# A change to a kernel

A Trainium2 kernel in Tile for eight cores. Each change is traced through the code before it is run; then its result is given, and at the end why.

## The inputs

From the reference program:

~~~python
kernel_name = 'mk_recurrent_d1_jaxref_r8_2ecb94'
~~~

The reference program's inputs, by name, type and shape, before any split over the cores:

~~~text
L0_attn_hidden_states: bfloat16 [8, 512, 256]
L0_attn_q_a_w: bfloat16 [192, 256]
L0_attn_q_a_ln_w: bfloat16 [192]
L0_attn_q_b_w: bfloat16 [3072, 192]
L0_attn_kv_a_w: bfloat16 [128, 256]
L0_attn_kv_a_ln_w: bfloat16 [64]
L0_attn_kv_b_w: bfloat16 [4096, 64]
L0_attn_o_w: bfloat16 [256, 2048]
L0_ffn_w1: bfloat16 [8, 256, 1024]
L0_ffn_b1: bfloat16 [8, 1024]
L0_ffn_w2: bfloat16 [8, 1024, 256]
L0_ffn_b2: bfloat16 [8, 256]
~~~

## The kernel

This version passes the check below.

~~~python
import ml_dtypes
import numpy as np
import concourse.bass as bass
from concourse import mybir
G8 = [list(range(8))]
CORES = ("core_a", "core_b", "hbm")
BF = mybir.dt.bfloat16
FH = mybir.dt.float16
F32 = mybir.dt.float32
ACT = mybir.ActivationFunctionType
ALU = mybir.AluOpType
AX = mybir.AxisListType
NEG = -1.0e30
def input_shard_spec():
    return {
        "L0_attn_hidden_states": (CORES, None, None),
        "L0_attn_q_b_w": (CORES, None),
        "L0_attn_kv_b_w": (CORES, None),
        "L0_attn_o_w": (None, CORES),
        "L0_ffn_w1": (CORES, None, None),
        "L0_ffn_b1": (CORES, None),
        "L0_ffn_w2": (CORES, None, None),
        "L0_ffn_b2": (CORES, None),
    }
def _tables():
    inv = 1.0 / 10000.0 ** (np.arange(0, 64, 2, dtype=np.float64) / 64)
    ang = np.outer(inv, np.arange(512))
    return np.concatenate([np.tile(np.cos(ang), (4, 1)), np.tile(np.sin(ang), (4, 1))], 1).astype(np.float16)
def _merge(*lists):
    keyed = [((k + 0.5) / len(l), i, k, f) for i, l in enumerate(lists) for k, f in enumerate(l)]
    for _, _, _, f in sorted(keyed, key=lambda e: e[:3]):
        f()
def kernel(tc, ins, outs):
    nc = tc.nc
    with (
        tc.sbuf_pool(name="sb", bufs=1) as sb,
        tc.sbuf_pool(name="wk", bufs=2) as wk,
        tc.psum_pool(name="pg", bufs=2) as pg,
        tc.psum_pool(name="pst", bufs=3) as pst,
        tc.psum_pool(name="po", bufs=2) as po,
        tc.manual_schedule(),
    ):
        _body(tc, nc, ins, outs[0], sb, wk, pg, pst, po)
def _body(tc, nc, ins, out, sb, wk, pg, pst, po):
    x = ins["L0_attn_hidden_states"]
    qaw, qln, qbw = ins["L0_attn_q_a_w"], ins["L0_attn_q_a_ln_w"], ins["L0_attn_q_b_w"]
    kvaw, kvln, kvbw = ins["L0_attn_kv_a_w"], ins["L0_attn_kv_a_ln_w"], ins["L0_attn_kv_b_w"]
    ow = ins["L0_attn_o_w"]
    w1, b1, w2, b2 = ins["L0_ffn_w1"], ins["L0_ffn_b1"], ins["L0_ffn_w2"], ins["L0_ffn_b2"]
    V, S, T, P = nc.vector, nc.scalar, nc.tensor, nc.gpsimd
    const = nc.inline_tensor(_tables(), name="consts")
    g_send = nc.dram_tensor("g_send", [8, 64 * 256], BF)
    g_recv = nc.dram_tensor("g_recv", [8, 64 * 256], BF)
    xs = sb.tile([128, 4, 256], BF, name="xs")
    qb_n = sb.tile([128, 2, 192], BF, name="qb_n")
    qb_r = sb.tile([128, 192], BF, name="qb_r")
    kvb = sb.tile([128, 4, 64], BF, name="kvb")
    owt = sb.tile([128, 2, 256], BF, name="owt")
    qa = sb.tile([128, 2, 256], BF, name="qa")
    kva = sb.tile([128, 256], BF, name="kva")
    vec = sb.tile([16, 128], BF, name="vec")
    b2z = sb.tile([128, 256], BF, name="b2z")
    w1t = sb.tile([128, 2, 1024], BF, name="w1t")
    w2t = sb.tile([128, 8, 256], BF, name="w2t")
    cs = sb.tile([128, 1024], FH, name="cs")
    cos, sin = cs[:, 0:512], cs[:, 512:1024]
    epsln = sb.tile([128, 1], F32, name="epsln")
    epsrm = sb.tile([128, 1], F32, name="epsrm")
    lnsc = sb.tile([128, 1], F32, name="lnsc")
    identB = sb.tile([128, 128], BF, name="identB")
    ident = sb.tile([128, 128], FH, name="identH")
    mask = sb.tile([128, 512], BF, name="mask")
    row0 = sb.tile([128, 128], BF, name="row0")
    onec = sb.tile([128, 2], BF, name="onec")
    o64 = sb.tile([128, 128], BF, name="o64")
    EWa = sb.tile([128, 8, 256], FH, name="EWa")
    EWb = sb.tile([128, 8, 256], FH, name="EWb")
    EWo = sb.tile([128, 8, 256], FH, name="EWo")
    S.preload_act_table_set("natural_log_exp_and_others")
    V.memset(identB[:], 1.0)
    V.memset(b2z[:], 0.0)
    V.memset(epsln[:], 1e-5)
    V.memset(epsrm[:], 1e-6)
    V.memset(lnsc[:], float(-0.5 * np.log(192.0)))
    V.memset(mask[:], 0.0)
    V.memset(onec[:], 1.0)
    V.memset(onec[64:128, 1:2], 0.0)
    V.memset(o64[:], 1.0 / 64)
    V.memset(o64[64:128, :], 0.0)
    V.memset(row0[:], 0.0)
    V.memset(row0[0:1, :], 1.0)
    P.affine_select(identB[:], identB[:], [[-1, 128]], ALU.is_equal, 0.0, base=0, channel_multiplier=1)
    P.tensor_copy(ident[:], identB[:])
    P.memset(EWb[64:128, :, :], 0.0)
    P.affine_select(mask[:, 384:512], mask[:, 384:512], [[-1, 128]], ALU.is_ge, NEG, base=0, channel_multiplier=1)
    xv = x[0].rearrange("(t p) f -> p t f", p=128)
    qbv = qbw.rearrange("(h d) q -> h d q", h=2)
    nc.sync.dma_start(out=xs[:, 0:2, :], in_=xv[:, 0:2, :])
    nc.scalar.dma_start(out=qb_n[:], in_=qbv[:, 0:128, :].rearrange("h d q -> d h q"))
    nc.sync.dma_start(out=xs[:, 2:4, :], in_=xv[:, 2:4, :])
    nc.scalar.dma_start(out=kvb[:], in_=kvbw.rearrange("(s d) c -> d s c", d=128))
    nc.sync.dma_start(out=qb_r[0:64, :], in_=qbv[0, 128:192, :])
    nc.scalar.dma_start(out=qa[:, 0, :], in_=qaw[0:128, :])
    nc.sync.dma_start(out=qb_r[64:128, :], in_=qbv[1, 128:192, :])
    nc.sync.dma_start(out=qa[0:64, 1, :], in_=qaw[128:192, :])
    nc.sync.dma_start(out=vec[8:11, 0:64], in_=qln.rearrange("(a b) -> a b", a=3))
    nc.sync.dma_start(out=vec[11:12, 0:64], in_=kvln[:].unsqueeze(0))
    nc.sync.dma_start(out=kva[:], in_=kvaw[:, :])
    nc.sync.dma_start(out=vec[0:8, :], in_=b1[0].rearrange("(a b) -> a b", a=8))
    nc.sync.dma_start(out=cs[:], in_=const[:, :])
    nc.sync.dma_start(out=w1t[:], in_=w1[0].rearrange("(c p) f -> p c f", p=128))
    nc.sync.dma_start(out=b2z[0:1, :], in_=b2[0:1, :])
    nc.sync.dma_start(out=w2t[:], in_=w2[0].rearrange("(c p) f -> p c f", p=128))
    nc.sync.dma_start(out=owt[:], in_=ow.rearrange("(c p) d -> p c d", p=128))
    def warm(n):
        pd = pst.tile([128, 512], F32, name="s_d", tag="s")
        for _ in range(n):
            T.matmul(pd[:], lhsT=identB[:], rhs=mask[:], start=True, stop=True)
    xn = sb.tile([128, 4, 256], FH, name="xn")
    xT = sb.tile([128, 8, 2, 64], FH, name="xT")
    xF = sb.tile([128, 8, 2, 64], FH, name="xF")
    mv = sb.tile([128, 4, 2], F32, name="mv")
    rs = sb.tile([128, 4], F32, name="rs")
    st = sb.tile([128, 4, 6], F32, name="st")
    for t in range(4):
        V.bn_stats(st[:, t, :], xs[:, t, :])
    for t in range(4):
        V.bn_aggr(mv[:, t, :], st[:, t, :])
    S.activation(rs[:], mv[:, :, 1], ACT.Ln, bias=epsln[:])
    S.activation(rs[:], rs[:], ACT.Exp, scale=-0.5)
    WGa = sb.tile([128, 256], FH, name="WGa")
    WGb = sb.tile([64, 256], FH, name="WGb")
    WGo = sb.tile([128, 256], FH, name="WGo")
    warm(7)
    pw = pst.tile([128, 512], F32, name="s_w", tag="s")
    for h in range(2):
        T.matmul(pw[:, 64 * h : 64 * h + 64], lhsT=qb_n[:, h, 0:128], rhs=kvb[:, 2 * h, :], start=True, stop=True)
    for h in range(2):
        T.matmul(pw[0:64, 128 + 64 * h : 192 + 64 * h], lhsT=qb_n[:, h, 128:192], rhs=kvb[:, 2 * h, :], start=True, stop=True)
    pr = pg.tile([128, 1024], BF, name="gb", tag="g")
    T.transpose(pr[:, 0:128], qb_r[:, 0:128], identB[:])
    T.transpose(pr[0:64, 128:256], qb_r[:, 128:192], identB[:])
    pv = po.tile([128, 512], F32, name="o_v", tag="o")
    for half, col, src in ((0, 8, 8), (1, 8, 9), (0, 9, 10), (0, 10, 11)):
        T.matmul(pv[64 * half : 64 * half + 64, col : col + 1], lhsT=vec[0:12, 0:64], rhs=identB[0:12, src : src + 1], start=True, stop=True)
    vecT = sb.tile([128, 16], F32, name="vecT")
    V.tensor_copy(vecT[:, 8:9], pv[:, 8:9])
    V.tensor_copy(vecT[0:64, 9:11], pv[0:64, 9:11])
    for t in range(4):
        V.tensor_scalar(xn[:, t, :], xs[:, t, :], mv[:, t, 0:1], rs[:, t : t + 1], ALU.subtract, ALU.mult)
    for dst, w, src in ((WGa, vecT[:, 8:9], (pw[:, 0:128], pr[:, 0:128])), (WGb, vecT[0:64, 9:10], (pw[0:64, 128:256], pr[0:64, 128:256]))):
        S.activation(dst[:, 0:128], src[0], ACT.Copy, scale=w)
        S.activation(dst[:, 128:256].rearrange("p (a h j) -> p h a j", a=2, h=2), src[1].rearrange("p (h a j) -> p h a j", h=2, a=2), ACT.Copy, scale=w)
    qaT = sb.tile([128, 2, 256], FH, name="qaT")
    kvT = sb.tile([128, 2, 256], FH, name="kvT")
    pk = pg.tile([128, 1024], BF, name="gb5", tag="g")
    for c in range(2):
        T.transpose(pk[:, 512 + 192 * c : 512 + 192 * c + 128], qa[:, 0, 128 * c : 128 * c + 128], identB[:])
        T.transpose(pk[:, 512 + 192 * c + 128 : 512 + 192 * c + 192], qa[0:64, 1, 128 * c : 128 * c + 128], identB[0:64, 0:64])
    for c in range(2):
        T.transpose(pk[:, 128 * c : 128 * c + 128], kva[:, 128 * c : 128 * c + 128], identB[:])
    pqv = pk[:, 512:896].rearrange("p (c f) -> p c f", c=2)
    S.copy(qaT[:, :, 0:192], pqv)
    S.copy(qaT[:, :, 192:256], pqv[:, :, 128:192])
    warm(2)
    pxs = []
    for c in range(2):
        px = po.tile([128, 1024], FH, name="o_x", tag="o")
        pxs.append(px)
        for t in range(4):
            T.transpose(px[:, 128 * t : 128 * t + 128], xn[:, t, 128 * c : 128 * c + 128], ident[:])
    V.tensor_copy(xT[:, :, 0, :], pxs[0][:, 0:512].rearrange("p (s f) -> p s f", s=8))
    S.copy(xT[:, :, 1, :], pxs[1][:, 0:512].rearrange("p (s f) -> p s f", s=8))
    pkv = pk[:, 0:256].rearrange("p (c f) -> p c f", c=2)
    V.tensor_copy(kvT[:, :, 0:128], pkv)
    V.tensor_copy(kvT[:, :, 128:192], pkv[:, :, 0:64])
    V.tensor_scalar(kvT[:, :, 192:224], pkv[:, :, 96:128], -1.0, None, ALU.mult)
    V.tensor_copy(kvT[:, :, 224:256], pkv[:, :, 64:96])
    fold = "p s c f -> p s (c f)"
    gather = "R p f -> S p R f"
    with tc.collective(replica_groups=G8, shared_outs=[EWa[:], EWb[:], xF[:]], sems=2) as cc:
        r0, r1 = cc.sems
        n0 = cc.remote_dma_broadcast_einops(EWa[:], WGa[:], remote_sem=r0, repeat=gather)
        n0 += cc.remote_dma_broadcast_einops(EWb[0:64], WGb[:], remote_sem=r0, repeat=gather)
        n1 = cc.remote_dma_broadcast_einops(xF[:].rearrange(fold), xT[:].rearrange(fold), remote_sem=r1, rearrange="R p S f -> S p R f")
        cc.wait_inc(r0, n0, acquire=[EWa[:], EWb[:]])
        cc.wait_inc(r1, n1, acquire=[xF[:]])
    KT = sb.tile([128, 512], FH, name="KT")
    CV = sb.tile([128, 4, 66], FH, name="CV")
    cq = sb.tile([128, 2, 512], FH, name="cq")
    sqq = sb.tile([128, 2, 512], BF, name="sqq")
    pqq = [pst.tile([128, 512], F32, name="s_q", tag="s") for a in range(2)]
    pkk = [pst.tile([128, 512], F32, name="s_k", tag="s"), pst.tile([128, 512], F32, name="y_k", tag="y", bufs=1)]
    for a in range(2):
        for c in range(2):
            T.matmul(pqq[a][:], lhsT=qaT[:, c, 128 * a : 128 * a + 128], rhs=xT[:, :, c, :], start=c == 0, stop=c == 1)
    V.tensor_copy(cq[:, 0, :], pqq[0][:])
    S.copy(cq[:, 1, :], pqq[1][:])
    for i in range(2):
        for c in range(2):
            T.matmul(pkk[i][:], lhsT=kvT[:, c, 128 * i : 128 * i + 128], rhs=xT[:, :, c, :], start=c == 0, stop=c == 1)
    for a in range(2):
        V.tensor_tensor(sqq[:, a, :], cq[:, a, :], cq[:, a, :], ALU.mult)
    sqk = sb.tile([128, 512], BF, name="sqk")
    S.activation(sqk[:], pkk[0][:], ACT.Square)
    pss = po.tile([128, 512], F32, name="o_k", tag="o")
    T.matmul(pss[:], lhsT=o64[:], rhs=sqk[:], start=True, stop=True)
    psq = po.tile([128, 512], F32, name="o_q", tag="o")
    for t in range(4):
        for a in range(2):
            T.matmul(psq[:, t : t + 1], lhsT=sqq[:, a, 128 * t : 128 * t + 128], rhs=onec[:, a : a + 1], start=a == 0, stop=a == 1)
    T.matmul(psq[:, 8:16], lhsT=vec[0:8, :], rhs=identB[0:8, 0:8], start=True, stop=True)
    rk = wk.tile([128, 512], F32, name="rk")
    nrq = sb.tile([128, 4], F32, name="nrq")
    S.activation(rk[0:64, :], pss[0:64, :], ACT.Ln, bias=epsrm[0:64])
    S.activation(nrq[:], psq[:, 0:4], ACT.Ln, bias=epsrm[:], scale=1.0 / 192)
    S.activation(rk[0:64, :], rk[0:64, :], ACT.Exp, scale=-0.5)
    S.activation(nrq[:], nrq[:], ACT.Exp, scale=-0.5, bias=lnsc[:])
    V.tensor_copy(vecT[:, 0:8], psq[:, 8:16])
    tk = wk.tile([128, 2, 512], FH, name="tk")
    V.tensor_tensor(tk[64:128, 0, :], pkk[0][64:128, :], cos[64:128, :], ALU.mult)
    V.tensor_tensor(tk[64:128, 1, :], pkk[1][64:128, :], sin[64:128, :], ALU.mult)
    EWx = sb.tile([128, 2, 2, 8, 64], FH, name="EWx")
    for a, E in enumerate((EWa, EWb)):
        V.tensor_copy(EWx[:, a].rearrange("p k r f -> p r k f"), E[:, :, 128:256].rearrange("p r (k f) -> p r k f", k=2))
    V.tensor_tensor(KT[64:128, :], tk[64:128, 0, :], tk[64:128, 1, :], ALU.add)
    V.scalar_tensor_tensor(KT[0:64, :], pkk[0][0:64, :], vecT[0:64, 10:11], rk[0:64, :], ALU.mult, ALU.mult)
    V.tensor_scalar(nrq[:], nrq[:], -1.0, None, ALU.mult)
    V.memset(CV[:, :, 64:66], 1.0)
    def values():
        pcv = pg.tile([128, 4, 64], FH, name="gb8", tag="g")
        for j in range(4):
            T.transpose(pcv[:, j, :], KT[0:64, 128 * j : 128 * j + 128], ident[0:64, 0:64])
        V.tensor_copy(CV[:, :, 0:64], pcv[:])
    owT = sb.tile([128, 2, 256], BF, name="owT")
    def out_weights():
        pt = pg.tile([128, 1024], BF, name="gb2", tag="g")
        for h in range(2):
            for c in range(2):
                T.transpose(pt[:, 256 * h + 128 * c : 256 * h + 128 * c + 128], owt[:, c, 128 * h : 128 * h + 128], identB[:])
        V.tensor_copy(owT[:].rearrange("p a b -> p (a b)"), pt[:, 0:512])
    def out_weights2():
        pwo = pg.tile([128, 512], F32, name="gwo", tag="g")
        for h in range(2):
            T.matmul(pwo[64 * h : 64 * h + 64, 0:256], lhsT=kvb[:, 2 * h + 1, :], rhs=owT[:, h, :], start=True, stop=True)
        V.tensor_scalar(WGo[:], pwo[:, 0:256], 0.5, None, ALU.mult)
        with tc.collective(replica_groups=G8, shared_outs=[EWo[:]], sems=1) as cc:
            (r,) = cc.sems
            n = cc.remote_dma_broadcast_einops(EWo[:], WGo[:], remote_sem=r, repeat=gather)
            cc.wait_inc(r, n, acquire=[EWo[:]])
    hT = sb.tile([128, 8, 512], BF, name="hT")
    g2 = sb.tile([128, 4, 256], BF, name="g2")
    yt = sb.tile([128, 4, 256], BF, name="yt")
    gg = sb.tile([128, 4, 256], BF, name="gg")
    def ffn1(f):
        def go():
            ph = pg.tile([128, 512], F32, name="g_h", tag="g")
            for c in range(2):
                T.matmul(ph[:], lhsT=w1t[:, c, 128 * f : 128 * f + 128], rhs=xF[:, :, c, :], start=c == 0, stop=c == 1)
            S.activation(hT[:, f, :], ph[:], ACT.Gelu, bias=vecT[:, f : f + 1])
        return go
    def ffn2(k, i):
        def go():
            if i == 0:
                ffp[k] = pst.tile([128, 512], F32, name="y_f", tag="y", bufs=1)
            pf = ffp[k]
            pfi = pf[:, 256 * i : 256 * i + 256]
            T.matmul(pfi, lhsT=row0[:], rhs=b2z[:], start=True, stop=False)
            for f in range(8):
                T.matmul(pfi, lhsT=hT[:, f, 256 * k + 128 * i : 256 * k + 128 * i + 128], rhs=w2t[:, f, :], start=False, stop=f == 7)
            if i == 1:
                yk = yt[:, 2 * k : 2 * k + 2, :].rearrange("p a b -> p (a b)")
                S.activation(yk, pf[:], ACT.Tanh, scale=0.5)
                V.scalar_tensor_tensor(g2[:, 2 * k : 2 * k + 2, :].rearrange("p a b -> p (a b)"), yk, 1.0, pf[:], ALU.add, ALU.mult)
        return go
    ffp = {}
    def send_gate():
        nc.sync.dma_start(out=g_send[:, :].rearrange("(b s) (c f) -> (s c) b f", s=2, c=64), in_=g2[:])
        with tc.collective(replica_groups=G8, shared_outs=[g_recv[:, :]], sems=1) as cc:
            (r,) = cc.sems
            n = cc.remote_dma_broadcast_einops(
                g_recv[:, :].rearrange("s c -> (s c)"), g_send[:, :].rearrange("s c -> (s c)"),
                remote_sem=r, rearrange="R (S c) -> S (R c)")
            cc.wait_inc(r, n, acquire=[g_recv[:, :]])
    Q = sb.tile([128, 16, 512], FH, name="Q")
    ropes = [sb.tile([128, 2, 2, 512], FH, name="ropes%d" % k) for k in range(2)]
    def project(dst, w):
        for a in range(2):
            T.matmul(dst, lhsT=w(a), rhs=cq[:, a, :], start=a == 0, stop=a == 1)
    def rope(G):
        def go():
            ab = wk.tile([128, 2, 512], FH, name="ab")
            for k in range(2):
                pab = pst.tile([128, 512], F32, name="s_r", tag="s")
                project(pab[:], lambda a: EWx[:, a, k, 2 * G : 2 * G + 2, :].rearrange("p r f -> p (r f)"))
                S.copy(ab[:, k, :], pab[:])
            tt = wk.tile([128, 4, 512], FH, name="tt")
            o12 = ropes[G // 2][:, :, G % 2, :]
            V.tensor_tensor(tt[:, 0:2, :], ab[:], cos.unsqueeze(1).broadcast_to([128, 2, 512]), ALU.mult)
            V.tensor_tensor(tt[:, 2:4, :], ab[:], sin.unsqueeze(1).broadcast_to([128, 2, 512]), ALU.mult)
            V.tensor_tensor(o12[:, 0, :], tt[:, 0, :], tt[:, 3, :], ALU.subtract)
            V.tensor_tensor(o12[:, 1, :], tt[:, 1, :], tt[:, 2, :], ALU.add)
        return go
    def place(k2):
        def go():
            Qg = Q[:].rearrange("p (g h) q -> p g h q", h=4)
            for hh in range(4):
                for k in range(2):
                    nc.sync.dma_start(out=Qg[64 + 32 * k : 96 + 32 * k, 2 * k2 : 2 * k2 + 2, hh, :], in_=ropes[k2][32 * hh : 32 * hh + 32, k, :, :])
        return go
    def nope(G):
        def go():
            nT = wk.tile([128, 2, 512], FH, name="nT")
            for k in range(2):
                pn = pst.tile([128, 512], F32, name="s_n", tag="s")
                project(pn[:], lambda a: (EWa, EWb)[a][:, 2 * G + k, 0:128])
                if k == 0:
                    S.copy(nT[:, k, :], pn[:])
                else:
                    V.tensor_copy(nT[:, k, :], pn[:])
            Qv = Q[:, 4 * G : 4 * G + 4, :].rearrange("p (r h) q -> p r h q", h=2)
            for h in range(2):
                nc.sync.dma_start(out=Qv[0:64, :, h, :], in_=nT[64 * h : 64 * h + 64, :, :])
        return go
    items = [(t, h, 2 if t > 1 else 4) for t in (3, 2, 1, 0) for h in range(0, 16, 2 if t > 1 else 4)]
    sc, pr_, pts, os_, ots, ys_ = {}, {}, {}, {}, {}, {}
    def s_max(n):
        t, h0, nh = items[n]
        kn = 128 * (t + 1)
        neg = wk.tile([128, 1024], F32, name="neg", bufs=3)
        nm = wk.tile([128, 4], F32, name="nm", bufs=3)
        sc[n] = (neg, nm)
        per = {3: 1, 2: 1, 1: 2, 0: 4}[t]
        for i in range(0, nh, per):
            pS = pst.tile([128, 512], F32, name="s_s", tag="s")
            for k in range(per):
                T.matmul(pS[:, k * kn : k * kn + kn], lhsT=Q[:, h0 + i + k, 128 * t : 128 * t + 128], rhs=KT[:, 0:kn], start=True, stop=True)
            for k in range(per):
                V.tensor_tensor_reduce(neg[:, (i + k) * kn : (i + k) * kn + kn], pS[:, k * kn : k * kn + kn], mask[:, 512 - kn : 512], nrq[:, t : t + 1], 3.0e38, ALU.add, ALU.min, nm[:, i + k : i + k + 1])
    def s_exp(n):
        t, h0, nh = items[n]
        kn = 128 * (t + 1)
        neg, nm = sc.pop(n)
        pp = pr_[n] = wk.tile([128, 1024], FH, name="pp", bufs=3)
        for i in range(nh):
            S.activation(pp[:, i * kn : i * kn + kn], neg[:, i * kn : i * kn + kn], ACT.Exp, scale=-1.0, bias=nm[:, i : i + 1])
    def s_tr(n):
        t, h0, nh = items[n]
        pp = pr_.pop(n)
        w = nh * 128 * (t + 1)
        ptp = pg.tile([128, 1024], FH, name="g_t", tag="g")
        for j in range(0, w, 128):
            T.transpose(ptp[:, j : j + 128], pp[:, j : j + 128], ident[:])
        pt_ = pts[n] = wk.tile([128, 1024], FH, name="pt_", bufs=3)
        if n % 2 == 1:
            S.copy(pt_[:, 0:w], ptp[:, 0:w])
        else:
            V.tensor_copy(pt_[:, 0:w], ptp[:, 0:w])
    def s_pv(n):
        t, h0, nh = items[n]
        pt_ = pts.pop(n)
        if h0 % 4 == 0:
            os_[t, h0 // 4] = (po.tile([128, 4, 66], F32, name="o6", tag="o"), wk.tile([128, 4, 64], FH, name="O"), wk.tile([128, 4], F32, name="rc"))
        pO, O, rc = os_[t, h0 // 4]
        for i in range(nh):
            for j in range(t + 1):
                b = 128 * (i * (t + 1) + j)
                T.matmul(pO[:, h0 % 4 + i, :], lhsT=pt_[:, b : b + 128], rhs=CV[:, j, :], start=j == 0, stop=j == t)
        if (h0 + nh) % 4 == 0:
            V.reciprocal(rc[:], pO[:, :, 64])
            V.tensor_tensor(O[:], pO[:, :, 0:64], rc[:].unsqueeze(2).broadcast_to([128, 4, 64]), ALU.mult)
    def s_ot(n):
        t, h0, nh = items[n]
        if (h0 + nh) % 4:
            return
        O = os_.pop((t, h0 // 4))[1]
        OT = ots[n] = wk.tile([128, 2, 128], FH, name="OT", bufs=3)
        pOT = po.tile([128, 8, 128], FH, name="o7", tag="o")
        for r in range(2):
            T.transpose(pOT[:, r, :], O[:, 2 * r : 2 * r + 2, :].rearrange("p a c -> p (a c)"), ident[:])
        S.copy(OT[:], pOT[:, 0:2, :])
    def s_proj(n):
        t, h0, nh = items[n]
        if n not in ots:
            return
        OT = ots.pop(n)
        g = h0 // 4
        if g == 0:
            ys_[t] = pst.tile([128, 512], F32, name="y_y", tag="y", bufs=1)
        for r in range(2):
            T.matmul(ys_[t][:, 0:256], lhsT=OT[:, r, :], rhs=EWo[:, 2 * g + r, :], start=g == 0 and r == 0, stop=g == 3 and r == 1)
    def s_out(n):
        t, h0, nh = items[n]
        if h0 + nh < 16:
            return
        pY = ys_.pop(t)
        ys = wk.tile([128, 256], F32, name="ys")
        yo = sb.tile([128, 256], BF, name="yo%d" % t)
        V.tensor_tensor(ys[:], pY[:, 0:256], gg[:, t, :], ALU.mult)
        V.tensor_tensor(yo[:], ys[:], xs[:, t, :], ALU.add)
        ya = sb.tile([128, 8, 256], BF, name="ya%d" % t)
        with tc.collective(replica_groups=G8, shared_outs=[ya[:]], sems=1) as cc:
            (r_,) = cc.sems
            n_ = cc.remote_dma_broadcast_einops(ya[:], yo[:], remote_sem=r_, repeat=gather)
            cc.wait_inc(r_, n_, acquire=[ya[:]])
        nc.sync.dma_start(out=out[:, 128 * t : 128 * t + 128, :].rearrange("b p f -> p b f"), in_=ya[:])
    ffn1(0)()
    values()
    out_weights()
    _merge([ffn1(f) for f in range(1, 8)], [rope(0), nope(0), rope(1), place(0), nope(1), rope(2), nope(2), rope(3), place(1), nope(3)])
    out_weights2()
    N = len(items)
    fill = {0: ffn2(0, 0), 1: ffn2(0, 1), 2: ffn2(1, 0), 3: ffn2(1, 1), 4: send_gate}
    fill[5] = lambda: nc.sync.dma_start(out=gg[:], in_=g_recv[:, :].rearrange("(t s) (c f) -> (s c) t f", s=2, c=64))
    stages = [s_max, s_exp, s_tr, s_pv, s_ot, s_proj, s_out]
    for n in range(N + 6):
        for k in (0, 2, 1, 3, 4, 5, 6):
            if 0 <= n - k < N:
                stages[k](n - k)
        if n in fill:
            fill[n]()
~~~

## The check

Each version is built for the chip and then run in the instruction-level simulator with its race detector on. The run must end, and the outputs must be finite and agree with the reference within bounds. A version can fail by a data race, a semaphore race, a deadlock, NaN or inf, wrong values, a read of memory that it has not written, or a refusal by the build. The simulator fills memory that was never written with NaN and refuses most reads of bytes that still belong to an earlier tile. Tile gives a tile its slot at its first write; tiles of one tag take their slots in the order in which the code first writes them, while other ready work may be reordered; a deadlock over slots is found when the kernel is built. The race detector takes semaphore waits and drains, with what follows from them, as order. Queue order serves between TensorE's matmuls and transposes, except in the row-tile case below; on another engine it does not order a compute instruction's write after an earlier compute instruction's read, whatever the distance. It also counts as data races, when nothing orders them, two engines on one PSUM bank and 32-partition quadrant, reads included; two matmuls from different row tiles of one tiling mode into one bank and quadrant; and two Pool instructions in which different Q7 cores both read or both write the same 16 partitions, the cores being counted from each operand's start partition. A wait on an engine's compute instruction covers its earlier compute instructions. Most reads of SBUF or PSUM bytes last written under another tensor's name are refused, padding included.

## Change 1, to the kernel above

~~~diff
--- before.py
+++ after.py
@@ -67,24 +67,26 @@
     epsln = sb.tile([128, 1], F32, name="epsln")
     epsrm = sb.tile([128, 1], F32, name="epsrm")
     lnsc = sb.tile([128, 1], F32, name="lnsc")
+    wz = sb.tile([128, 512], BF, name="wz")
     identB = sb.tile([128, 128], BF, name="identB")
     ident = sb.tile([128, 128], FH, name="identH")
     mask = sb.tile([128, 512], BF, name="mask")
     row0 = sb.tile([128, 128], BF, name="row0")
-    onec = sb.tile([128, 2], BF, name="onec")
+    o192 = sb.tile([128, 2, 128], BF, name="o192")
     o64 = sb.tile([128, 128], BF, name="o64")
     EWa = sb.tile([128, 8, 256], FH, name="EWa")
     EWb = sb.tile([128, 8, 256], FH, name="EWb")
     EWo = sb.tile([128, 8, 256], FH, name="EWo")
     S.preload_act_table_set("natural_log_exp_and_others")
     V.memset(identB[:], 1.0)
+    V.memset(wz[:], 0.0)
     V.memset(b2z[:], 0.0)
     V.memset(epsln[:], 1e-5)
     V.memset(epsrm[:], 1e-6)
     V.memset(lnsc[:], float(-0.5 * np.log(192.0)))
     V.memset(mask[:], 0.0)
-    V.memset(onec[:], 1.0)
-    V.memset(onec[64:128, 1:2], 0.0)
+    V.memset(o192[:], 1.0)
+    V.memset(o192[64:128, 1, :], 0.0)
     V.memset(o64[:], 1.0 / 64)
     V.memset(o64[64:128, :], 0.0)
     V.memset(row0[:], 0.0)
@@ -98,24 +100,22 @@
     nc.sync.dma_start(out=xs[:, 0:2, :], in_=xv[:, 0:2, :])
     nc.scalar.dma_start(out=qb_n[:], in_=qbv[:, 0:128, :].rearrange("h d q -> d h q"))
     nc.sync.dma_start(out=xs[:, 2:4, :], in_=xv[:, 2:4, :])
+    nc.scalar.dma_start(out=vec[8:11, 0:64], in_=qln.rearrange("(a b) -> a b", a=3))
     nc.scalar.dma_start(out=kvb[:], in_=kvbw.rearrange("(s d) c -> d s c", d=128))
     nc.sync.dma_start(out=qb_r[0:64, :], in_=qbv[0, 128:192, :])
+    nc.scalar.dma_start(out=vec[11:12, 0:64], in_=kvln[:].unsqueeze(0))
     nc.scalar.dma_start(out=qa[:, 0, :], in_=qaw[0:128, :])
     nc.sync.dma_start(out=qb_r[64:128, :], in_=qbv[1, 128:192, :])
     nc.sync.dma_start(out=qa[0:64, 1, :], in_=qaw[128:192, :])
-    nc.sync.dma_start(out=vec[8:11, 0:64], in_=qln.rearrange("(a b) -> a b", a=3))
-    nc.sync.dma_start(out=vec[11:12, 0:64], in_=kvln[:].unsqueeze(0))
     nc.sync.dma_start(out=kva[:], in_=kvaw[:, :])
     nc.sync.dma_start(out=vec[0:8, :], in_=b1[0].rearrange("(a b) -> a b", a=8))
     nc.sync.dma_start(out=cs[:], in_=const[:, :])
     nc.sync.dma_start(out=w1t[:], in_=w1[0].rearrange("(c p) f -> p c f", p=128))
     nc.sync.dma_start(out=b2z[0:1, :], in_=b2[0:1, :])
-    nc.sync.dma_start(out=w2t[:], in_=w2[0].rearrange("(c p) f -> p c f", p=128))
-    nc.sync.dma_start(out=owt[:], in_=ow.rearrange("(c p) d -> p c d", p=128))
     def warm(n):
         pd = pst.tile([128, 512], F32, name="s_d", tag="s")
         for _ in range(n):
-            T.matmul(pd[:], lhsT=identB[:], rhs=mask[:], start=True, stop=True)
+            T.matmul(pd[:], lhsT=wz[:, 0:128], rhs=wz[:], start=True, stop=True)
     xn = sb.tile([128, 4, 256], FH, name="xn")
     xT = sb.tile([128, 8, 2, 64], FH, name="xT")
     xF = sb.tile([128, 8, 2, 64], FH, name="xF")
@@ -140,12 +140,12 @@
     pr = pg.tile([128, 1024], BF, name="gb", tag="g")
     T.transpose(pr[:, 0:128], qb_r[:, 0:128], identB[:])
     T.transpose(pr[0:64, 128:256], qb_r[:, 128:192], identB[:])
-    pv = po.tile([128, 512], F32, name="o_v", tag="o")
+    pv = pg.tile([128, 512], F32, name="g_v", tag="g")
     for half, col, src in ((0, 8, 8), (1, 8, 9), (0, 9, 10), (0, 10, 11)):
         T.matmul(pv[64 * half : 64 * half + 64, col : col + 1], lhsT=vec[0:12, 0:64], rhs=identB[0:12, src : src + 1], start=True, stop=True)
     vecT = sb.tile([128, 16], F32, name="vecT")
-    V.tensor_copy(vecT[:, 8:9], pv[:, 8:9])
-    V.tensor_copy(vecT[0:64, 9:11], pv[0:64, 9:11])
+    S.copy(vecT[:, 8:9], pv[:, 8:9])
+    S.copy(vecT[0:64, 9:11], pv[0:64, 9:11])
     for t in range(4):
         V.tensor_scalar(xn[:, t, :], xs[:, t, :], mv[:, t, 0:1], rs[:, t : t + 1], ALU.subtract, ALU.mult)
     for dst, w, src in ((WGa, vecT[:, 8:9], (pw[:, 0:128], pr[:, 0:128])), (WGb, vecT[0:64, 9:10], (pw[0:64, 128:256], pr[0:64, 128:256]))):
@@ -160,6 +160,8 @@
     for c in range(2):
         T.transpose(pk[:, 128 * c : 128 * c + 128], kva[:, 128 * c : 128 * c + 128], identB[:])
     pqv = pk[:, 512:896].rearrange("p (c f) -> p c f", c=2)
+    nc.scalar.dma_start(out=w2t[:], in_=w2[0].rearrange("(c p) f -> p c f", p=128))
+    nc.scalar.dma_start(out=owt[:], in_=ow.rearrange("(c p) d -> p c d", p=128))
     S.copy(qaT[:, :, 0:192], pqv)
     S.copy(qaT[:, :, 192:256], pqv[:, :, 128:192])
     warm(2)
@@ -194,38 +196,36 @@
     for a in range(2):
         for c in range(2):
             T.matmul(pqq[a][:], lhsT=qaT[:, c, 128 * a : 128 * a + 128], rhs=xT[:, :, c, :], start=c == 0, stop=c == 1)
-    V.tensor_copy(cq[:, 0, :], pqq[0][:])
-    S.copy(cq[:, 1, :], pqq[1][:])
+    for a in range(2):
+        S.activation(sqq[:, a, :], pqq[a][:], ACT.Square)
     for i in range(2):
         for c in range(2):
             T.matmul(pkk[i][:], lhsT=kvT[:, c, 128 * i : 128 * i + 128], rhs=xT[:, :, c, :], start=c == 0, stop=c == 1)
+    psq = po.tile([128, 512], F32, name="o_q", tag="o")
     for a in range(2):
-        V.tensor_tensor(sqq[:, a, :], cq[:, a, :], cq[:, a, :], ALU.mult)
+        T.matmul(psq[:], lhsT=o192[:, a, :], rhs=sqq[:, a, :], start=a == 0, stop=a == 1)
+    rq = sb.tile([128, 512], F32, name="rq")
+    rk = sb.tile([128, 512], F32, name="rk")
     sqk = sb.tile([128, 512], BF, name="sqk")
+    S.activation(rq[:], psq[:], ACT.Ln, bias=epsrm[:], scale=1.0 / 192)
+    S.activation(rq[:], rq[:], ACT.Exp, scale=-0.5, bias=lnsc[:])
     S.activation(sqk[:], pkk[0][:], ACT.Square)
     pss = po.tile([128, 512], F32, name="o_k", tag="o")
     T.matmul(pss[:], lhsT=o64[:], rhs=sqk[:], start=True, stop=True)
-    psq = po.tile([128, 512], F32, name="o_q", tag="o")
-    for t in range(4):
-        for a in range(2):
-            T.matmul(psq[:, t : t + 1], lhsT=sqq[:, a, 128 * t : 128 * t + 128], rhs=onec[:, a : a + 1], start=a == 0, stop=a == 1)
-    T.matmul(psq[:, 8:16], lhsT=vec[0:8, :], rhs=identB[0:8, 0:8], start=True, stop=True)
-    rk = wk.tile([128, 512], F32, name="rk")
-    nrq = sb.tile([128, 4], F32, name="nrq")
+    T.matmul(pv[:, 16:24], lhsT=vec[0:8, :], rhs=identB[0:8, 0:8], start=True, stop=True)
     S.activation(rk[0:64, :], pss[0:64, :], ACT.Ln, bias=epsrm[0:64])
-    S.activation(nrq[:], psq[:, 0:4], ACT.Ln, bias=epsrm[:], scale=1.0 / 192)
     S.activation(rk[0:64, :], rk[0:64, :], ACT.Exp, scale=-0.5)
-    S.activation(nrq[:], nrq[:], ACT.Exp, scale=-0.5, bias=lnsc[:])
-    V.tensor_copy(vecT[:, 0:8], psq[:, 8:16])
-    tk = wk.tile([128, 2, 512], FH, name="tk")
+    tk = sb.tile([128, 2, 512], FH, name="tk")
     V.tensor_tensor(tk[64:128, 0, :], pkk[0][64:128, :], cos[64:128, :], ALU.mult)
     V.tensor_tensor(tk[64:128, 1, :], pkk[1][64:128, :], sin[64:128, :], ALU.mult)
+    V.tensor_copy(vecT[:, 0:8], pv[:, 16:24])
+    for a in range(2):
+        V.tensor_tensor(cq[:, a, :], pqq[a][:], rq[:], ALU.mult)
     EWx = sb.tile([128, 2, 2, 8, 64], FH, name="EWx")
     for a, E in enumerate((EWa, EWb)):
         V.tensor_copy(EWx[:, a].rearrange("p k r f -> p r k f"), E[:, :, 128:256].rearrange("p r (k f) -> p r k f", k=2))
     V.tensor_tensor(KT[64:128, :], tk[64:128, 0, :], tk[64:128, 1, :], ALU.add)
     V.scalar_tensor_tensor(KT[0:64, :], pkk[0][0:64, :], vecT[0:64, 10:11], rk[0:64, :], ALU.mult, ALU.mult)
-    V.tensor_scalar(nrq[:], nrq[:], -1.0, None, ALU.mult)
     V.memset(CV[:, :, 64:66], 1.0)
     def values():
         pcv = pg.tile([128, 4, 64], FH, name="gb8", tag="g")
@@ -283,7 +283,7 @@
                 remote_sem=r, rearrange="R (S c) -> S (R c)")
             cc.wait_inc(r, n, acquire=[g_recv[:, :]])
     Q = sb.tile([128, 16, 512], FH, name="Q")
-    ropes = [sb.tile([128, 2, 2, 512], FH, name="ropes%d" % k) for k in range(2)]
+    ropes = sb.tile([128, 2, 4, 512], FH, name="ropes")
     def project(dst, w):
         for a in range(2):
             T.matmul(dst, lhsT=w(a), rhs=cq[:, a, :], start=a == 0, stop=a == 1)
@@ -295,22 +295,20 @@
                 project(pab[:], lambda a: EWx[:, a, k, 2 * G : 2 * G + 2, :].rearrange("p r f -> p (r f)"))
                 S.copy(ab[:, k, :], pab[:])
             tt = wk.tile([128, 4, 512], FH, name="tt")
-            o12 = ropes[G // 2][:, :, G % 2, :]
+            o12 = ropes[:, :, G, :]
             V.tensor_tensor(tt[:, 0:2, :], ab[:], cos.unsqueeze(1).broadcast_to([128, 2, 512]), ALU.mult)
             V.tensor_tensor(tt[:, 2:4, :], ab[:], sin.unsqueeze(1).broadcast_to([128, 2, 512]), ALU.mult)
             V.tensor_tensor(o12[:, 0, :], tt[:, 0, :], tt[:, 3, :], ALU.subtract)
             V.tensor_tensor(o12[:, 1, :], tt[:, 1, :], tt[:, 2, :], ALU.add)
         return go
-    def place(k2):
-        def go():
-            Qg = Q[:].rearrange("p (g h) q -> p g h q", h=4)
-            for hh in range(4):
-                for k in range(2):
-                    nc.sync.dma_start(out=Qg[64 + 32 * k : 96 + 32 * k, 2 * k2 : 2 * k2 + 2, hh, :], in_=ropes[k2][32 * hh : 32 * hh + 32, k, :, :])
-        return go
+    def place():
+        Qg = Q[:].rearrange("p (g h) q -> p g h q", h=4)
+        for hh in range(4):
+            for k in range(2):
+                nc.sync.dma_start(out=Qg[64 + 32 * k : 96 + 32 * k, :, hh, :], in_=ropes[32 * hh : 32 * hh + 32, k, :, :])
     def nope(G):
         def go():
-            nT = wk.tile([128, 2, 512], FH, name="nT")
+            nT = wk.tile([128, 2, 512], FH, name="nT", bufs=4)
             for k in range(2):
                 pn = pst.tile([128, 512], F32, name="s_n", tag="s")
                 project(pn[:], lambda a: (EWa, EWb)[a][:, 2 * G + k, 0:128])
@@ -320,7 +318,7 @@
                     V.tensor_copy(nT[:, k, :], pn[:])
             Qv = Q[:, 4 * G : 4 * G + 4, :].rearrange("p (r h) q -> p r h q", h=2)
             for h in range(2):
-                nc.sync.dma_start(out=Qv[0:64, :, h, :], in_=nT[64 * h : 64 * h + 64, :, :])
+                nc.gpsimd.dma_start(out=Qv[0:64, :, h, :], in_=nT[64 * h : 64 * h + 64, :, :])
         return go
     items = [(t, h, 2 if t > 1 else 4) for t in (3, 2, 1, 0) for h in range(0, 16, 2 if t > 1 else 4)]
     sc, pr_, pts, os_, ots, ys_ = {}, {}, {}, {}, {}, {}
@@ -336,7 +334,7 @@
             for k in range(per):
                 T.matmul(pS[:, k * kn : k * kn + kn], lhsT=Q[:, h0 + i + k, 128 * t : 128 * t + 128], rhs=KT[:, 0:kn], start=True, stop=True)
             for k in range(per):
-                V.tensor_tensor_reduce(neg[:, (i + k) * kn : (i + k) * kn + kn], pS[:, k * kn : k * kn + kn], mask[:, 512 - kn : 512], nrq[:, t : t + 1], 3.0e38, ALU.add, ALU.min, nm[:, i + k : i + k + 1])
+                V.tensor_tensor_reduce(neg[:, (i + k) * kn : (i + k) * kn + kn], pS[:, k * kn : k * kn + kn], mask[:, 512 - kn : 512], -1.0, 3.0e38, ALU.add, ALU.min, nm[:, i + k : i + k + 1])
     def s_exp(n):
         t, h0, nh = items[n]
         kn = 128 * (t + 1)
@@ -405,13 +403,13 @@
             cc.wait_inc(r_, n_, acquire=[ya[:]])
         nc.sync.dma_start(out=out[:, 128 * t : 128 * t + 128, :].rearrange("b p f -> p b f"), in_=ya[:])
     ffn1(0)()
-    values()
-    out_weights()
-    _merge([ffn1(f) for f in range(1, 8)], [rope(0), nope(0), rope(1), place(0), nope(1), rope(2), nope(2), rope(3), place(1), nope(3)])
+    ffn1(1)()
+    _merge([ffn1(f) for f in range(2, 5)], [rope(0), rope(1), rope(2), rope(3), place])
+    _merge([ffn1(f) for f in range(5, 8)], [nope(0), values, nope(1), out_weights, nope(2), nope(3)])
     out_weights2()
     N = len(items)
-    fill = {0: ffn2(0, 0), 1: ffn2(0, 1), 2: ffn2(1, 0), 3: ffn2(1, 1), 4: send_gate}
-    fill[5] = lambda: nc.sync.dma_start(out=gg[:], in_=g_recv[:, :].rearrange("(t s) (c f) -> (s c) t f", s=2, c=64))
+    fill = {1: ffn2(0, 0), 2: ffn2(0, 1), 3: ffn2(1, 0), 4: ffn2(1, 1), 5: send_gate}
+    fill[6] = lambda: nc.sync.dma_start(out=gg[:], in_=g_recv[:, :].rearrange("(t s) (c f) -> (s c) t f", s=2, c=64))
     stages = [s_max, s_exp, s_tr, s_pv, s_ot, s_proj, s_out]
     for n in range(N + 6):
         for k in (0, 2, 1, 3, 4, 5, 6):
~~~

### Trace

1. Hunks in order.
 - Tiles and memsets: `wz` [128,512] BF and `o192` [128,2,128] BF appear; `onec` goes.
 - DMAs: the `qln` and `kvln` loads move to the scalar queue. The `w2t` and `owt` loads move to the scalar queue after the WG activations.
 - `warm` reads `wz` instead of `identB` and `mask`.
 - `pv` moves from tag "o" to tag "g" (`bufs=2`); its copies move to ScalarE.
 - Query norm: `psq` becomes a [128,512] broadcast sum, `rq` replaces `nrq`, and `cq` is written scaled. `rk` and `tk` move to `sb`. The bias transpose goes to `pv[:, 16:24]`.
 - `ropes` becomes one tile and `place` takes no argument. `nT` gets `bufs=4`, and its DMAs move to gpsimd.
 - `tensor_tensor_reduce` takes -1.0 in place of `nrq`.
 - The merge lists are rearranged, and the `fill` keys move up by one.

2. New names: who writes before the first read? `V.memset(wz[:], 0.0)` covers both operands of `warm`. `o192` is set to 1, then `o192[64:128, 1, :]` to 0, before `psq`. `rq` is written whole by the Ln before the Exp and `cq` read it. `rk` is written and read only at `[0:64]`. `onec` and `nrq` have no reader left: the `psq` loop, the negation and the `s_max` operand all changed.

3. `vec` and `pv`. `lhsT=vec[0:12, 0:64]` reads rows 0 to 11, filled by the loads of rows 0:8, 8:11 and 11:12. All three still stand before the read, and Tile waits on each DMA whatever its queue. `pv[:, 8:9]` gets both halves, and `pv[0:64, 9:11]` gets its two columns. Columns 16 to 23 are written later by a `start=True` matmul with M=128. That clears the bank's written bits, but nothing accumulates in `pv`, so no value depends on them.

4. Does holding `pv` in "g" lock the two slots? First writes run `pr` (slot 0), `pv` (slot 1), `pk`, then the first `g_h`.
 `pk` now needs `pr` released. Its last readers are the ScalarE activations into WGa and WGb, which need `vecT`, the ScalarE copies of `pv`, and TensorE matmuls issued before `pk`. None of them waits on `pk`.
 `pv` is released by `V.tensor_copy(vecT[:, 0:8], pv[:, 16:24])`. On TensorE its producer follows `pss`; no other "g" tile is first written between `pk` and that copy. `ffn1(0)` can take `pk`'s slot after the kvT copies, `ffn1(1)` takes `pv`'s. No cycle.

5. Tag "o", two slots: `o_x` 0, `o_x` 1, `psq`, `pss`, then `o6`. `psq` waits for the VectorE copy of `pxs[0]`, `pss` for the ScalarE copy of `pxs[1]`; both copies precede. `psq` is read by Ln and `pss` by Ln, so both are free before `o6`.
 ScalarE's order is Square, Square, Ln on `psq`, Exp, Square on `pkk[0]`, Ln on `pss`. TensorE's is `pqq`, `pkk`, `psq`, `pss`, `pv`. Each wait points to an earlier instruction.

6. Tag "s", three slots: `s_d` 0, `s_w` 1, `s_d` 2, `s_q` 0 and 1, `s_k` 2. `pqq` now lives until the `cq` multiplies. The next takers are `rope(0)`'s `s_r` tiles, whose matmuls read `cq` anyway. The third `s_r` needs `pkk[0]` free, which follows the `KT[0:64]` write, printed before `ffn1(0)()`. PSUM banks still total 2 + 3 + 1 + 2 = 8.

7. Bank conflicts. Could ScalarE's Square and VectorE's `cq` multiply read one `pqq` bank together? `cq` needs `rq`, which needs `psq`, which needs both `sqq` halves: data order closes it. For `pv`, the ScalarE reads end before the TensorE write, and VectorE reads after it; Tile also serializes a same-bank pair of two engines. `pkk[0]` has ScalarE's Square and VectorE's `tk`, and the same tracker covers them. The Trainium skill's PSUM page makes even read with read a collision, so this tracking matters.

8. Norm values. qaT columns 192:256 duplicate 128:192, so chunk a=1 holds 64 true channels on partitions 0 to 63 and copies on 64 to 127. The zeroed half of `o192` drops the copies, leaving 192 channels. All 128 output rows carry the same sum per token. `rq` = exp(-0.5·ln(sum/192 + 1e-6) - 0.5·ln 192), the factor once in `nrq`, now per token along the free axis, as `cq` stores tokens. All that follows up to the scores is linear in `cq`.
 With scale -1.0, `neg` is -(score + mask) and `nm` its minimum; masked entries become 1e30 and exp gives 0. The old product with `nrq` has the same sign and size. Scaled queries are near 0.07, well inside fp16. An immediate in place of a [P,1] pointer is the simpler scalar form for VectorE.

9. Operand legality. `cq` takes one PSUM input and one SBUF input, start partition 0. ScalarE writes `sqq` and `vecT` to SBUF. `psq[:]` is 512 fp32 columns, exactly one bank. The gpsimd DMAs move fp16 to fp16 in SBUF, with no transpose.

10. Rope and place. `o12 = ropes[:, :, G, :]` is [128,2,512], so `o12[:, 0, :]` and `[:, 1, :]` still index k. In `place`, the destination for hh=0, k=0 is `Qg[64:96, :, 0, :]`, [32,4,512], and the source `ropes[0:32, 0, :, :]` has the same shape. For hh=3, k=1 they are `Qg[96:128, :, 3, :]` and `ropes[96:128, 1, :, :]`. The third axis is G on both sides, so eight DMAs cover heads 0 to 15.

11. Merge order. First list: rope0, ffn2, rope1, ffn3, rope2, rope3, ffn4, place. All four ropes precede `place`, passed uncalled and run by `f()`. Second: nope0, ffn5, values, nope1, ffn6, out_weights, nope2, ffn7, nope3. `values` follows KT and precedes every `s_pv`; `out_weights` precedes `out_weights2`. Functions ffn 0 to 7 all run. Each new "g" tile is drained by its own function, so two slots suffice.

12. gpsimd queue. `nT` has four slots for four calls, so no reuse. The DMAs write partitions 0:64 of Q and `place` writes 64:128, disjoint. The Trainium skill's SBUF page warns that descriptor generation on Pool starves while VectorE holds the shared port; that is delay, not a cycle. VectorE's copy into `nT` finishes without Pool. These DMAs depend on the first collective and precede the second in program order; every core has the same order. The engine behind the collective helpers is not printed; the visible dependencies only point backwards.

13. Fill shift. Iterations 1 to 4 run ffn2, 5 the send, 6 the `gg` load. Tag "y" has one slot: `y_k`, `y_f`, `y_f`, then `y_y`. The first `y_y` is `s_proj(1)` at iteration 6; the second `y_f` is read at 4. `s_out(7)` reads `gg` at iteration 13, after the load at 6. At the end nothing changes.

14. Space: `wz`, `o192`, `rq` and two more `nT` slots add about 7.5 KiB, and moving `rk` and `tk` out of double buffering gives back 4. The big tiles sum to well under 208 KiB, far from the limit.

15. Weighing: no fault was found. The riskiest new access is `pv` living in "g" from the weight copies to the bias copy; `V.tensor_copy(vecT[:, 0:8], pv[:, 16:24])`, placed before the second `g_h`, closes it. Some doubt remains about the unseen collective helpers beside Pool DMAs. The forecast is a pass.

Verdict before the run: it passes the check (chance of passing: 86 in 100).

### Result

The version passed the check.

## Why change 1 passed

A near version deadlocked:

~~~text
concourse.bass_interp.DeadlockException: Deadlock detected!
Tile y_y_680 (needed by I-681, InstMatmult from kernel.py::389) is waiting for a slot of tag 'y' of pool 'pst' (bufs=1); all of that tag's slots are held by y_f_638.
If the tiles on a line above must be live at the same time, raise bufs= for their tag or give some of them another tag.
Core 0, ins I-682, InstMatmult from kernel.py::389 deadlocked waiting for instruction I-681, InstMatmult from kernel.py::389 to start in instruction I-682
Core 0, ins I-686, InstMatmult from kernel.py::335 deadlocked waiting for instruction I-682, InstMatmult from kernel.py::389 to start in instruction I-686
[cut]
~~~

From that version to this one:

~~~diff
--- before.py
+++ after.py
@@ -409,6 +409,6 @@
     out_weights2()
     N = len(items)
-    fill = {1: ffn2(0, 0), 3: ffn2(0, 1), 5: ffn2(1, 0), 7: ffn2(1, 1), 8: send_gate}
-    fill[9] = lambda: nc.sync.dma_start(out=gg[:], in_=g_recv[:, :].rearrange("(t s) (c f) -> (s c) t f", s=2, c=64))
+    fill = {1: ffn2(0, 0), 2: ffn2(0, 1), 3: ffn2(1, 0), 4: ffn2(1, 1), 5: send_gate}
+    fill[6] = lambda: nc.sync.dma_start(out=gg[:], in_=g_recv[:, :].rearrange("(t s) (c f) -> (s c) t f", s=2, c=64))
     stages = [s_max, s_exp, s_tr, s_pv, s_ot, s_proj, s_out]
     for n in range(N + 6):
~~~

The near version broke at tag "y", which has one slot (`bufs=1`) shared by `y_k`, two `y_f` tiles and then `y_y`. `s_proj(1)` is the first to write `y_y`: `items[1]` has `h0` = 2, so `g` = 0, and stage index 5 puts it in iteration 6. Within an iteration the stages come before `fill[n]()`.

The line that keeps it right is `fill = {1: ffn2(0, 0), 2: ffn2(0, 1), 3: ffn2(1, 0), 4: ffn2(1, 1), 5: send_gate}`. The second `y_f` is first written in iteration 3. Its last readers, the Tanh and the `scalar_tensor_tensor`, are traced in iteration 4.

The near version had `5: ffn2(1, 0), 7: ffn2(1, 1)`. There the second `y_f` (`y_f_638`, since the first one's readers are already traced in iteration 3) takes the slot in iteration 5, and its readers come only in iteration 7. `y_y_680`, in iteration 6, therefore waits for a slot whose release needs matmuls issued after it. The message says this: the tag's only slot is "held by y_f_638", I-682 waits for I-681, and I-686 for I-682, so the later matmuls cannot start. The rule behind it is that a tile's release depends on all its accessors, so it holds its slot until they are done.

On a chip. No chip run of this version is shown, and a pass in the simulator leaves that open.

The trace in hindsight. The forecast was right. Step 13 decided it: it gives `s_proj(1)` at iteration 6 and the second `y_f` read at 4, and both recount correctly. Step 15 instead ranks `pv` in "g" as riskiest, while the near version broke at "y".

Step 10 is false in "The third axis is G on both sides": G is the third axis of `ropes`, but `g` is the second axis of `Qg`. After slicing it is the second axis of [32,4,512] on both sides, so the shapes still match.

The merge orders, the 8 banks and the 7.5 and 4 KiB recount correctly. Step 14's "far from the limit" rested on no printed total, and step 12 left the collective helpers open. The pass shows that the tiles fit and that the helpers raised no fault in the build and simulator; it does not show how far off the limit is.

To carry over. When filler work sharing a one-slot PSUM tag is rescheduled in a software pipeline, work out the iteration in which the next tile of that tag is first written. Check that the earlier tile's release needs no matmuls issued after that first write.
